# A change to a kernel

A Trainium2 kernel in raw Bass. Each change is traced through the code before it is run; then its result is given, and at the end why.

## The inputs

From the reference program:

~~~python
kernel_name = 'mk_gnn_resnorm_d2_gnn_r16_554ca6'
~~~

The reference program's inputs, by name, type and shape:

~~~text
x: float32 [6250, 256]
src: int32 [100000]
dst: int32 [100000]
edge_type_3: int32 [100000]
node_type_4: int32 [6250]
L0_gnn_W: float32 [256, 256]
L1_gnn_W_Q: float32 [3, 4, 8, 32, 32]
L1_gnn_W_K: float32 [3, 4, 8, 32, 32]
L1_gnn_W_V: float32 [3, 4, 8, 32, 32]
L1_gnn_W_E: float32 [3, 3, 8, 32, 32]
L1_gnn_mu: float32 [3, 8, 3]
L1_gnn_Wo: float32 [3, 256, 256]
L1_gnn_bo: float32 [3, 256]
L1_gnn_ln1_g: float32 [3, 256]
L1_gnn_ln1_b: float32 [3, 256]
L1_gnn_ln2_g: float32 [3, 256]
L1_gnn_ln2_b: float32 [3, 256]
L1_gnn_w1: float32 [3, 256, 1024]
L1_gnn_b1: float32 [3, 1024]
L1_gnn_w2: float32 [3, 1024, 256]
L1_gnn_b2: float32 [3, 256]
L1_gnn_out_g: float32 [256]
L1_gnn_out_b: float32 [256]
~~~

## The kernel

This version passes the check below. Parts that the changes do not touch are left out, as marked.

~~~python
import concourse.bass as bass
from concourse import mybir
from contextlib import ExitStack
F32 = mybir.dt.float32
I32 = mybir.dt.int32
BF16 = mybir.dt.bfloat16
U8 = mybir.dt.uint8
ALU = mybir.AluOpType
ACT = mybir.ActivationFunctionType
AX = mybir.AxisListType
PE_ENGINE = mybir.EngineType.PE
DVE_ENGINE = mybir.EngineType.DVE
ACT_ENGINE = mybir.EngineType.Activation
P = 128
N, E, D = 6250, 100000, 256
LAYERS, HEADS, HD = 3, 8, 32
NODE_TYPES, EDGE_TYPES = 4, 3
HIDDEN = 4 * D
WINDOWS = 50
# ... lines 20 to 23 left out
TILES = 16
DUOS = TILES // 2
NT = 832
BLOCKS = NT // TILES
PAIRS = NT // 2
RING = 16
# ... lines 30 to 33 left out
TURN_BANKS, IOTA_BANK = 2, 2
assert E // P + WINDOWS <= NT and N <= TYPE_STEP and NPAD < NOWHERE and NT % (2 * TILES) == 0 and TURNS % 2 == 0 and ROUNDS == TURNS
CHUNKS = -(-(NT + 1) // P)
# ... lines 37 to 42 left out
UROW = HEADS * UHEAD
# ... lines 44 to 48 left out
MARKS = CHUNKS * P // TILES
LOT = 8
LOT_DUOS = LOT // 2
# ... lines 52 to 60 left out
def need(eng, sem, value):
    if isinstance(value, int) and value <= 0:
        return
    eng.wait_ge(sem, value)
# ... lines 65 to 69 left out
def end_phase(nc, sems):
    engines = (nc.sync, nc.scalar, nc.vector, nc.tensor)
    for k, s in enumerate(sems):
# ... lines 73 to 85 left out
def reciprocal_sqrt(v, value, root, bits, half, done, count):
    at = [count]
    def then(inst):
        at[0] += 1
        inst.then_inc(done, 1)
        v.wait_ge(done, at[0])
# ... lines 92 to 99 left out
def constants(nc, g):
    with ExitStack() as ctx:
# ... lines 102 to 108 left out
        loaded = ctx.enter_context(nc.semaphore("const_loaded"))
        turned = ctx.enter_context(nc.semaphore("const_turned"))
        whole = N // P
        with nc.Block() as block:
# ... lines 113 to 120 left out
            def _(t):
                t.wait_ge(made, 6)
                t.wait_ge(masks, 3)
                t.transpose(g.ps[:, 0, 0:WINDOWS], type_rows_f[:], g.ident[0:WINDOWS, 0:WINDOWS]).then_inc(turned, 1)
            @block.gpsimd
            def _(pool):
                nc.gpsimd.memset(g.ident[:], 0.0).then_inc(made, 1)
# ... lines 128 to 131 left out
                nc.gpsimd.affine_select(out=g.tile_hot[:], in_=g.tile_hot[:], compare_op=ALU.is_ge, fill=0.0,
                                        base=0, pattern=[[-HEADS, TILES]], channel_multiplier=1).then_inc(made, 1)
# ... lines 134 to 138 left out
                nc.gpsimd.iota(diff[:], [[-1, P]], P, 1).then_inc(made, 1)
            @block.vector
            def _(v):
# ... lines 142 to 147 left out
                v.tensor_single_scalar(diff[:], diff[:], HEADS - 1, ALU.bitwise_and).then_inc(masks, 1)
                v.wait_ge(masks, 1)
                v.tensor_single_scalar(g.same_head[:], diff[:], 0, ALU.is_equal).then_inc(masks, 1)
                v.tensor_scalar(g.minus_ident[:], g.ident[:], -1.0, None, ALU.mult)
                v.tensor_copy(g.ident_b[:], g.ident[:])
# ... lines 153 to 157 left out
                for k in range(NODE_TYPES):
                    v.tensor_scalar(g.type_hot[:, :, k], type_col[:], float(k), None, ALU.is_equal)
        end_phase(nc, [made, masks, cleared, loaded, turned])
def index_tiles(nc, g):
    with ExitStack() as ctx:
        def sb(name, shape, dt=F32):
            return ctx.enter_context(nc.sbuf_tensor(name, shape, dt))
        def sem(name):
            s = ctx.enter_context(nc.semaphore(name))
            sems.append(s)
            return s
        sems = []
# ... lines 170 to 178 stand in the diff
        limit_col = sb("ix_limit_col", [P, 1])
        tile_iota = sb("ix_tile_iota", [P, CHUNKS])
        low = sb("ix_low", [P, CHUNKS, WINDOWS])
        first = sb("ix_first", [P, 1])
        probe = sb("ix_probe", [P, 1], I32)
        probed_rows = sb("ix_probed_rows", [P, P], I32)
# ... lines 185 to 187 left out
        end_col = sb("ix_end_col", [P, 1])
        end_diag = sb("ix_end_diag", [P, WINDOWS])
        work = sb("ix_work", [P, 12, WINDOWS])
        ints = sb("ix_ints", [P, WINDOWS], I32)
        mask = sb("ix_mask", [P, CHUNKS, WINDOWS])
# ... lines 193 to 199 stand in the diff
        listed = sb("ix_listed", [P, CHUNKS, 2 * P])
# ... lines 201 to 224 stand in the diff
        low_ready, low_counted, probe_ready, probed, end_ready, end_spread = (
            sem("ix_low_ready"), sem("ix_low_counted"), sem("ix_probe_ready"), g.probed, sem("ix_end_ready"),
            sem("ix_end_spread"))
        vec, base_ready, wdiag_ready, wrow_spread, wrow_copied = (
            sem("ix_vec"), sem("ix_base_ready"), sem("ix_wdiag_ready"), sem("ix_wrow_spread"), sem("ix_wrow_copied"))
# ... lines 230 to 244 stand in the diff
        tail = E // P - full * P
        rest = E % P
        with nc.Block() as block:
            @block.sync
            def _(sp):
                for a, src in enumerate((g.dst, g.src, g.edge_type)):
                    done = loaded if a == 0 else loaded_rest
                    sp.dma_start(raw[:, a, 0:full, :], src[0:full * P * P].rearrange("(c s e) -> s c e", c=full, s=P)).then_inc(done, 16)
                    if a == 0:
                        sp.wait_ge(cleared, 2)
                    sp.dma_start(raw[0:tail, a, full, :], src[full * P * P:E - rest].rearrange("(s e) -> s e", e=P)).then_inc(done, 16)
                    sp.dma_start(raw[tail:tail + 1, a, full, 0:rest], src[E - rest:E].rearrange("(s e) -> s e", s=1)).then_inc(done, 16)
                sp.wait_ge(loaded, 48)
                sp.dma_start(g.dst_d.rearrange("(c s) e -> s c e", s=P), raw[:, 0]).then_inc(rowed, 16)
                sp.wait_ge(packed, 1)
                sp.dma_start(g.pack_d[:, 0:P].rearrange("(c s) e -> s c e", s=P), pack[:]).then_inc(tabled, 16)
                sp.dma_start(g.pack_d[0:P - 1, P:2 * P], pack[1:P, 0, :]).then_inc(tabled, 16)
                sp.dma_start(g.pack_d[P - 1:(CHUNKS - 1) * P + P - 1, P:2 * P].rearrange("(c s) e -> s c e", s=P),
                             pack[:, 1:CHUNKS, :]).then_inc(tabled, 16)
# ... lines 264 to 275 left out
                sp.dma_start(g.key_d.rearrange("(c p) e -> p c e", p=P), key_row[:]).then_inc(stored, 16)
# ... lines 277 to 279 left out
            def _(pool):
                nc.gpsimd.iota(raw[:, 1, full, :], [[1, P]], 0, 0).then_inc(cleared, 1)
                nc.gpsimd.iota(limit_row[:], [[P, WINDOWS]], P, 0, allow_small_or_imprecise_dtypes=True)
                nc.gpsimd.iota(limit_col[:], [[0, 1]], P, P, allow_small_or_imprecise_dtypes=True)
                nc.gpsimd.iota(tile_iota[:], [[P, CHUNKS]], 0, 1, allow_small_or_imprecise_dtypes=True).then_inc(iotas, 1)
                pool.wait_ge(rowed, 16)
                pool.wait_ge(probe_ready, 1)
                nc.gpsimd.indirect_dma_start(probed_rows[:], None, g.dst_d, bass.IndirectOffsetOnAxis(probe[:], 0)).then_inc(probed, 16)
                pool.wait_ge(tabled, 48)
                pool.wait_ge(base_ready, 1)
# ... lines 290 to 296 stand in the diff
                    for j in range(2):
                        fetch_source(nc, g, n, j, g.idx_x[:, 2 * n + j:2 * n + j + 1])
            @block.tensor
            def _(t):
                t.wait_ge(low_ready, 1)
                for c in range(CHUNKS):
                    mm = t.matmul(ps[0:WINDOWS, 0, K_COL], low[:, c, :], g.ones[:, 0:1], start=c == 0, stop=c == CHUNKS - 1)
                mm.then_inc(low_counted, 1)
# ... lines 305 to 307 left out
                for c in range(CHUNKS):
                    mm = t.matmul(ps[:, 4 + c // 4, (c % 4) * P:(c % 4 + 1) * P], g.ones[:], wdiag[:, c, :], start=True, stop=True)
                mm.then_inc(wrow_spread, 1)
                for c in range(CHUNKS):
                    t.wait_ge(place_ready, c + 1)
# ... lines 313 to 341 stand in the diff
                    tr.then_inc(idx_turned, 1)
            @block.scalar
# ... lines 344 to 354 stand in the diff
                act.wait_ge(x_in, 16 * (-(-whole // (2 * CHUNK)) + 1))
                act.wait_ge(scales_ready, 1)
                for k in range(1, WINDOWS // CHUNK, 2):
                    for w in range(k * CHUNK, (k + 1) * CHUNK):
                        d = act.activation(x_rows[:, w, :], x_rows[:, w, :], ACT.Copy, scale=g.dis[:, w:w + 1])
                    d.then_inc(scaled_too, 1)
                act.wait_ge(idx_turned, 2)
                act.copy(g.idx_kv[:, 0:512], ps[:, 2, :])
                act.copy(g.idx_kv[:, 512:NT], ps[:, 3, 0:NT - 512])
            @block.vector
            def _(v):
                steps = [0]
                def then(inst):
                    steps[0] += 1
                    inst.then_inc(vec, 1)
                    v.wait_ge(vec, steps[0])
# ... lines 371 to 382 stand in the diff
                shape = [P, CHUNKS, WINDOWS]
                v.tensor_tensor(low[:], sample_f[:, :, None].to_broadcast(shape), limit_row[:, None, :].to_broadcast(shape),
                                ALU.is_lt).then_inc(low_ready, 1)
                v.tensor_single_scalar(low_bits[:], raw[:, 0], P - 1, ALU.bitwise_and)
                v.wait_ge(loaded_rest, 96)
                then(v.scalar_tensor_tensor(out=pack[:], in0=raw[:, 2], scalar=float(TYPE_STEP), in1=raw[:, 1], op0=ALU.mult, op1=ALU.add))
                v.scalar_tensor_tensor(out=pack[:], in0=pack[:], scalar=float(P), in1=low_bits[:], op0=ALU.mult, op1=ALU.add).then_inc(packed, 1)
# ... lines 390 to 396 left out
                then(v.scalar_tensor_tensor(out=end_col[:], in0=first[:], scalar=float(P), in1=count_col[:], op0=ALU.mult, op1=ALU.add))
                v.tensor_scalar(end_diag[:], g.ident[:, 0:WINDOWS], end_col[:], None, ALU.mult).then_inc(end_ready, 1)
# ... lines 399 to 421 left out
                v.tensor_single_scalar(base_row[:], base[:], 7, ALU.arith_shift_right).then_inc(base_ready, 1)
# ... lines 423 to 427 left out
                v.tensor_scalar(tv[:, WIN_P], tv[:, WIN], float(P), None, ALU.mult)
                then(v.tensor_scalar(tv[:, BEYOND], tile_iota[:], float(NT), None, ALU.is_ge))
                then(v.tensor_tensor(tv[:, WIN_NEXT], tv[:, WIN], tv[:, BEYOND], ALU.add))
                for c in range(CHUNKS):
                    d = v.tensor_scalar(wdiag[:, c, :], g.ident[:], tv[:, WIN_NEXT, c:c + 1], None, ALU.mult)
                d.then_inc(wdiag_ready, 1)
                for c in range(CHUNKS):
                    v.tensor_scalar(spare[:, c, :], g.iota[:], tv[:, LIVE, c:c + 1], float(4 * P), ALU.is_ge, ALU.mult)
                v.wait_ge(listed_in, 16 * CHUNKS)
                for k, shift in enumerate(SHIFTS):
                    width = P + shift - 1
                    then(v.copy_predicated(listed[:, :, 0:width], shift_bits[:, k, :, None].to_broadcast([P, CHUNKS, width]),
                                           listed[:, :, shift:shift + width]))
                then(v.tensor_copy(unpacked[:], listed[:, :, 0:P]))
                then(v.tensor_single_scalar(low_bits[:], unpacked[:], P - 1, ALU.bitwise_and))
                for c in range(CHUNKS):
                    v.tensor_tensor(place[:, c, :], low_bits[:, c, :], spare[:, c, :], ALU.add).then_inc(place_ready, 1)
# ... lines 445 to 476 stand in the diff
                then(v.tensor_scalar(work[:, SAFE], work[:, DEG], 1.0, None, ALU.max))
                reciprocal_sqrt(v, work[:, SAFE], work[:, ROOT], ints[:], work[:, HALF], vec, steps[0])
                steps[0] += RSQRT_SIGNALS
                v.scalar_tensor_tensor(out=g.dis[:], in0=work[:, DEG], scalar=0.0, in1=work[:, ROOT],
                                       op0=ALU.is_gt, op1=ALU.mult).then_inc(scales_ready, 1)
                v.wait_ge(scales_ready, 1)
                v.wait_ge(x_in, 16 * (-(-whole // (2 * CHUNK)) + 1))
                for k in range(0, WINDOWS // CHUNK, 2):
                    rows = x_rows[:, k * CHUNK:(k + 1) * CHUNK, :]
                    v.tensor_tensor(rows, rows, g.dis[:, k * CHUNK:(k + 1) * CHUNK, None].to_broadcast([P, CHUNK, D]),
                                    ALU.mult).then_inc(scaled, 1)
                then(v.tensor_tensor(spare[:], place[:], tv[:, WIN_P, :, None].to_broadcast([P, CHUNKS, P]), ALU.add))
                then(v.scalar_tensor_tensor(out=key_row[:], in0=spare[:], scalar=1.0, in1=valid[:], op0=ALU.add, op1=ALU.mult))
                v.tensor_scalar(key_row[:], key_row[:], -1.0, None, ALU.add).then_inc(key_row_ready, 1)
                v.memset(g.before[:, 0:1], 1.0)
                v.tensor_scalar(g.before[:, 1:BLOCKS], wrow[:, TILES - 1:NT - 1:TILES], -float(P), 1.0, ALU.mult, ALU.add)
                OWN, NEXT, LAST = range(3)
                def banks(of):
# ... lines 495 to 552 left out
                then(v.tensor_scalar(marks[:, START_W], marks[:, START_W], 1.0, None, ALU.add))
                then(v.scalar_tensor_tensor(out=marks[:, END_W], in0=marks[:, START_W], scalar=-float(ZERO_ROW),
                                            in1=marks[:, GOES_ON], op0=ALU.add, op1=ALU.mult))
                pairs = g.tab[0:1, 0:2 * BLOCKS].rearrange("p (b c) -> p b c", c=2)
                v.tensor_scalar(pairs[:, :, 0], marks[0:1, START_W, 0:BLOCKS], float(UROW), None, ALU.mult)
                v.tensor_scalar(pairs[:, :, 1], marks[0:1, END_W, 0:BLOCKS], float(ZERO_ROW), float(UROW), ALU.add, ALU.mult)
                first_bank = SUM_BANK * 512
                own, following, previous = bank_row[:, OWN], bank_row[:, NEXT], bank_row[:, LAST]
                banks(wrow[:])
# ... lines 562 to 565 left out
                then(v.memset(row_tmp[:], 0.0))
                banks(stretch)
                table(g.tab, LOTS, WORDS, 32, 0, 2 * LAG_Q, wrow, UROW, 2 * UROW)
                table(g.tab, LOTS, WORDS, 32, LOT, 2 * LAG_SUM, own, 512, first_bank)
                table(g.tab, LOTS, WORDS, 32, 2 * LOT, 2 * LAG_SUM, following, 512, first_bank)
# ... lines 571 to 577 stand in the diff
        bass.IndirectOffsetOnAxis(index, 0)).then_inc(g.landed[k], 16)
def gather_tiles(nc, pool, idx, used, fetch, first=0):
    for n in range(first, PAIRS):
        for sem in used:
            need_apart(pool, sem, n - RING + 1)
        for j in range(2):
            fetch(n % RING, j, idx[:, 2 * n + j:2 * n + j + 1])
GCN_EVAC = 3
BRING = 4
def gcn_edges(nc, g):
    with ExitStack() as ctx:
        def sb(name, shape, dt=F32):
            return ctx.enter_context(nc.sbuf_tensor(name, shape, dt))
        def sem(name):
            s = ctx.enter_context(nc.semaphore(name))
            sems.append(s)
            return s
        sems = []
        rows = g.gcn_rows
        hot = sb("gc_hot", [P, RING, 2, P])
# ... lines 598 to 619 left out
        with nc.Block() as block:
            @block.sync
            def _(sp):
                def load_keys(i):
                    for b in range(2):
                        tiles = g.key_d[bass.ds(2 * TILES * i + TILES * b, TILES), :]
                        sp.dma_start(kt[:, b, :], tiles[:, None, :].to_broadcast([TILES, HEADS, P])).then_inc(keys_in[b], 16)
# ... lines 627 to 634 left out
                def turn(i, last=False):
                    store_hots(i, 0)
                    need_apart(sp, rec_ready, i + 1)
                    sp.dma_start(g.rec_d[bass.ds(2 * i, 2)].rearrange("b p r -> p b r"), rec[:]).then_inc(stored, 16)
# ... lines 639 to 656 left out
            def _(act):
                def evacuate(n, j, words, w):
                    source, dest = flat[:, bass.ds(words[w], D)], g.sums[:, bass.ds(words[LOT + w], D)]
# ... lines 660 to 663 left out
                    act.copy(dest, source).then_inc(evacuated, 1)
                def turn(i, last=False):
                    for k in range(2 if last else RING):
# ... lines 667 to 672 left out
                        if not last:
# ... lines 674 to 678 left out
                            act.copy(hot_b[:, k % BRING], hot[:, k]).then_inc(hot_b_made, 1)
                            act.copy(hot8[:, b, u, :], hot[:, k].rearrange("p j n -> p (j n)")).then_inc(hot8_made, 1)
# ... lines 681 to 688 left out
            def _(t):
# ... lines 690 to 693 left out
                def turn(i):
                    for k in range(RING):
# ... lines 696 to 699 left out
                        at = [flat[:, bass.ds(words[2 * (k % LOT_DUOS) + j], D)] for j in range(2)]
# ... lines 701 to 705 left out
                        for j in range(2):
                            mm = t.matmul(g.ps[:, k % TURN_BANKS, j * P:(j + 1) * P], hot_b[:, k % BRING, j, :], g.ident_b[:],
                                          start=True, stop=True)
                        mm.then_inc(hot_b_turned, 1)
                        t.wait_ge(g.landed[k], 32 * i + 32)
                        for j in range(2):
                            mm = t.matmul(at[j], hot[:, k, j, :], rows[:, (2 * k + j) * D:(2 * k + j + 1) * D],
                                          start=False, stop=True, skip_group_check=True)
                            if j == 1:
                                mm.then_inc(summed, 1)
# ... lines 716 to 728 left out
            def _(v):
# ... lines 730 to 773 left out
                def make_hot(i, k):
                    n = RING * i + k
                    if k == 0:
                        need(v, hot_ready, n)
                        v.tensor_copy(place[:], g.minus_place[:, bass.ds(2 * RING * i, 2 * RING)]).then_inc(placed, 1)
# ... lines 779 to 781 left out
                    v.tensor_tensor(hot[:, k], minus_iota[:, None, :].to_broadcast([P, 2, P]),
                                    place[:, 2 * k:2 * k + 2, None].to_broadcast([P, 2, P]),
                                    ALU.is_equal).then_inc(hot_ready, 1)
                def copy_columns(i, k):
                    b, u = divmod(k, DUOS)
                    v.wait_ge(summed, RING * i + k + 1)
# ... lines 788 to 822 left out
def row_scales(v, s, rows, done, count):
# ... lines 824 to 827 left out
    of = slice(rows[0], rows[-1] + 1)
    v.wait_ge(done, count + 2)
    v.tensor_scalar(s.var[:, of], s.mom[:, of, 1], EPS, None, ALU.add).then_inc(done, 1)
# ... lines 831 to 885 left out
def gcn_nodes(nc, g):
    with ExitStack() as ctx:
        def sb(name, shape, dt=F32):
            return ctx.enter_context(nc.sbuf_tensor(name, shape, dt))
        def sem(name):
            s = ctx.enter_context(nc.semaphore(name))
            sems.append(s)
            return s
# ... lines 894 to 897 left out
        at = sb("gn_at", [P, 2, 2, 2, P])
# ... lines 899 to 901 left out
        scaled, turned, copied, mixed, added, vec, scales_ready, normed, normed_too, stored = (
            sem("gn_scaled"), sem("gn_turned"), sem("gn_copied"), sem("gn_mixed"), sem("gn_added"), sem("gn_vec"),
            sem("gn_scales_ready"), sem("gn_normed"), sem("gn_normed_too"), sem("gn_stored"))
        MIX_BANKS, PER_BATCH, LAG_NORM = 4, BATCH // 2, 7
        SHARED = STEPS - 3
        ps = g.ps
        pj = Projection(nc, g, 0, sb, sem, 6)
        pj.rows = lambda n, b: y[:, bass.ds(n, 1)].rearrange("p a c -> p (a c)")
        with nc.Block() as block:
            @block.sync
            def _(sp):
                sp.dma_start(w[:], g.gcn_w.rearrange("(c k) n -> k c n", c=2)).then_inc(w_in, 16)
                for k in range(BATCHES):
                    some = batch_of(k)
                    sp.dma_start(y[:, some[0]:some[-1] + 1], windows_in(g.x_d, some)).then_inc(x_in[k], 16)
                pj.load_weights(sp)
                for k in range(BATCHES):
                    some = batch_of(k)
# ... lines 920 to 922 left out
                    for dram in (g.x_d, g.x1_d):
                        sp.dma_start(windows_in(dram, some), y[:, some[0]:some[-1] + 1]).then_inc(stored, 16)
# ... lines 925 to 927 left out
            def _(t):
                def turn(n):
                    t.wait_ge(scaled, n + 1)
                    need(t, copied, n - 1)
                    for q in range(2 * windows_of(n)):
                        tr = t.transpose(ps[:, n % 2, q * P:(q + 1) * P], a[:, n % 2, q // 2, (q % 2) * P:(q % 2 + 1) * P],
                                         g.ident[:])
                    tr.then_inc(turned, 1)
                def mix(n):
                    t.wait_ge(copied, n + 1)
                    need(t, added, n - MIX_BANKS + 1)
                    for k in range(windows_of(n)):
                        for c in range(2):
                            mm = t.matmul(ps[:, 2 + n % MIX_BANKS, k * D:(k + 1) * D], at[:, n % 2, k, c, :], w[:, c, :],
                                          start=c == 0, stop=c == 1)
                    mm.then_inc(mixed, 1)
# ... lines 944 to 957 left out
            def _(act):
                def scale(n):
                    need(act, turned, n - 1)
                    for k, win in enumerate(step_of(n)):
                        d = act.activation(a[:, n % 2, k], g.sums[:, UROW * (win + 1):UROW * (win + 1) + D], ACT.Copy,
                                           scale=g.dis[:, win:win + 1])
                    d.then_inc(scaled, 1)
                def copy(n):
                    act.wait_ge(turned, n + 1)
                    need(act, mixed, n - 1)
                    width = 2 * windows_of(n) * P
                    act.copy(at[:, n % 2].rearrange("p w c n -> p (w c n)")[:, 0:width], ps[:, n % 2, 0:width]).then_inc(copied, 1)
                def normalize(n):
                    batch = n // PER_BATCH
                    act.wait_ge(scales_ready, batch + 1)
                    for win in step_of(n):
                        at_scale = win % BATCH
                        d = act.activation(y[:, win], y[:, win], ACT.Identity, bias=m.shift[:, batch % 2, at_scale:at_scale + 1],
                                           scale=m.rstd[:, batch % 2, at_scale:at_scale + 1])
# ... lines 977 to 1015 left out
            def _(v):
# ... lines 1017 to 1041 left out
                v.wait_ge(scales_ready, BATCHES)
# ... lines 1043 to 1051 left out
class Projection:
# ... lines 1053 to 1056 left out
        def sb(name, shape):
            return stage_sb(name + ("_next" if weight_bank == 3 else ""), shape)
# ... lines 1059 to 1077 left out
    def load_weights(self, sp):
        g, of = self.g, bass.ds(self.layer, 1)
        for t in range(NODE_TYPES):
            sp.dma_start(self.wk[t * HD:(t + 1) * HD, :, :], g.w_k[of, t].rearrange("a h d e -> (a d) h e")).then_inc(self.k_in, 16)
        sp.dma_start(self.we[:], g.w_e[of].rearrange("a t h m e -> (a m) t h e")).then_inc(self.k_in, 16)
        sp.dma_start(self.mu[:].rearrange("p h t -> p (h t)"),
                     g.mu[of].rearrange("a h t -> a (h t)").to_broadcast([P, HEADS * EDGE_TYPES])).then_inc(self.k_in, 16)
        for t in range(NODE_TYPES):
            rows = slice(t * HD, (t + 1) * HD)
            for dram, dest in ((g.w_q, self.w[rows, :, 0, :]), (g.w_v, self.w[rows, :, 1, :])):
                sp.dma_start(dest, dram[of, t].rearrange("a h d e -> (a d) h e")).then_inc(self.w_in, 16)
    def store_all(self, sp):
        g = self.g
        def store(i, both=True):
            for b in range(2 if both else 1):
                n = 2 * i + b
                sp.wait_ge(self.out_k, n + 1)
                rows = g.tab_d[:, bass.ds(P * n, P), :].rearrange("t p c -> p t c")
                sp.dma_start(rows[:, :, 0:D], self.ks[:, b].rearrange("p t h e -> p t (h e)")).then_inc(self.stored[b], 16)
# ... lines 1097 to 1105 left out
    def turn_weights(self, t):
        t.wait_ge(self.k_in, 16 * (NODE_TYPES + 2))
        for h in range(HEADS):
            tr = t.transpose(self.g.ps[0:HD, self.weight_bank + h // 4, (h % 4) * P:(h % 4 + 1) * P], self.wk[:, h, :], self.g.ident[:])
        tr.then_inc(self.kt_turned, 1)
    def mix_weights(self, t):
        t.wait_ge(self.kt_copied, 1)
        for h in range(HEADS):
            mm = t.matmul(self.g.ps[:, self.weight_bank + h // 4, (h % 4) * EDGE_TYPES * HD:(h % 4 + 1) * EDGE_TYPES * HD],
                          self.wkt[:, h, :], self.we[:, :, h, :], start=True, stop=True)
        mm.then_inc(self.w_mixed, 1)
    def turn(self, t, n, b):
        t.wait_ge(self.masked, n + 1)
        need(t, self.copied, n)
        for h in range(HEADS):
            tr = t.transpose(self.g.ps[:, h // 4, (h % 4) * P:(h % 4 + 1) * P],
                             self.xm[:, b, h].rearrange("p t d -> p (t d)"), self.g.ident[:])
        tr.then_inc(self.turned, 1)
    def mix(self, t, n, b):
# ... lines 1125 to 1127 left out
        for k, heads in enumerate(self.BANK_HEADS):
            for h in heads:
                mm = t.matmul(self.bank(b, k)[:, h - heads[0]], self.xmt[:, b, h, :], self.w[:, h], start=True, stop=True)
# ... lines 1131 to 1150 left out
    def copy(self, act, n, b):
        act.wait_ge(self.turned, n + 1)
        need(act, self.mixed, n - 1)
        act.copy(self.xmt[:, b].rearrange("p (k h) n -> p k (h n)", k=2), self.g.ps[:, 0:2, :]).then_inc(self.copied, 1)
# ... lines 1155 to 1205 left out
HRING = 4
WRING = 4
# ... lines 1208 to 1210 left out
class NodeWeights:
    def __init__(self, nc, ctx, tag):
        def sb(name, shape):
            return ctx.enter_context(nc.sbuf_tensor(name + tag, shape, F32))
# ... lines 1215 to 1218 left out
        self.rows = sb("nw_rows", [P, 6, D])
        self.loaded = ctx.enter_context(nc.semaphore("nw_loaded"))
def attention_edges(nc, g, layer, nw):
    with ExitStack() as ctx:
        def sb(name, shape, dt=F32):
            return ctx.enter_context(nc.sbuf_tensor(name + g.tag, shape, dt))
        def sem(name):
            s = ctx.enter_context(nc.semaphore(name))
            sems.append(s)
            return s
# ... lines 1229 to 1232 left out
        hot = sb("at_hot", [P, HRING, 2, P])
# ... lines 1234 to 1259 left out
        ps = g.ps
        flat = ps[:].rearrange("p b c -> p (b c)")
        SOFT_BANK, WEIGHT_BANK, Q_BANKS = 3, 2, 2
# ... lines 1263 to 1272 left out
        def steps(i, emit):
            for k in range(RING):
                def at(lag, k=k):
# ... lines 1276 to 1295 left out
        with nc.Block() as block:
# ... lines 1297 to 1340 left out
            def _(act):
                def evacuate(n, j, words, w, first_of_block=None):
                    source, dest = flat[:, bass.ds(words[w], UROW)], g.sums[:, bass.ds(words[LOT + w], UROW)]
# ... lines 1344 to 1391 left out
            def _(t):
# ... lines 1393 to 1396 left out
                def emit(k, at, i, words):
# ... lines 1398 to 1400 left out
                    if now := at(LAG_SUM):
# ... lines 1402 to 1408 left out
                        for j in range(2):
                            mm = t.matmul(own[j], hot[:, slot % HRING, j, :], wv[:, slot % WRING, j, :],
# ... lines 1411 to 1434 left out
                    if now := at(LAG_Q):
# ... lines 1436 to 1441 left out
                        for j in range(2):
                            mm = t.matmul(ps[:, slot % Q_BANKS, j * D:(j + 1) * D], hot_t[:, slot % HRING, j, :], q_rows[j],
# ... lines 1444 to 1570 left out
def attention_nodes(nc, g, layer, nw, following=None):
    with ExitStack() as ctx:
        def sb(name, shape, dt=F32):
            return ctx.enter_context(nc.sbuf_tensor(name + g.tag, shape, dt))
        def sem(name):
            s = ctx.enter_context(nc.semaphore(name))
            sems.append(s)
            return s
        sems = []
        wo, w1, w2, b1_row, rows, w_in = nw.wo, nw.w1, nw.w2, nw.b1_row, nw.rows, nw.loaded
# ... lines 1581 to 1583 left out
        some = sb("an_some", [P, 2, 2, HEADS])
        part = sb("an_part", [P, 2, 2, HEADS])
        a = sb("an_a", [P, 2, 2, D])
        at = sb("an_at", [P, 2, 2, P])
# ... lines 1588 to 1595 left out
        peeled, after = (4, 3) if last else (2, 2)
# ... lines 1597 to 1613 left out
        ps = g.ps
# ... lines 1615 to 1634 left out
        with nc.Block() as block:
# ... lines 1636 to 1672 left out
            def _(t):
# ... lines 1674 to 1676 left out
                def emit(n, b, i):
                    if real(n):
                        t.wait_ge(averaged, n + 1)
                        need(t, a_copied, n)
                        for q in range(2 * windows_of(n)):
                            tr = t.transpose(ps[:, 0, q * P:(q + 1) * P], a[:, b, q // 2, (q % 2) * P:(q % 2 + 1) * P], g.ident[:])
                        tr.then_inc(a_turned, 1)
                    if real(n - 2):
                        t.wait_ge(activated, HC * (n - 1) - 2)
                        need(t, vec2, CHAIN2 * (n - 3) + 1)
                        for w in range(windows_of(n - 2) if isinstance(n, int) else 2):
                            for c in range(HC):
                                if w == 0 and c == HC - 2:
                                    t.wait_ge(activated, HC * (n - 1))
                                mm = t.matmul(ps[:, 7, w * D:(w + 1) * D], ht[:, c, w * P:(w + 1) * P], w2[:, c, :],
                                              start=c == 0, stop=c == HC - 1)
                        mm.then_inc(fed, 1)
                    if real(n - 1):
# ... lines 1695 to 1697 left out
                        for c in range(2):
                            for w in range(wins):
                                q = 2 * c + w
                                tr = t.transpose(ps[:, 2, q * P:(q + 1) * P], x1[:, 1 - b, w, c * P:(c + 1) * P], g.ident[:])
                        tr.then_inc(x1_turned, 1)
                    if real(n):
                        t.wait_ge(a_copied, n + 1)
                        need(t, vec1, CHAIN1 * (n - 1) + 1)
                        for w in range(windows_of(n)):
                            for c in range(2):
                                mm = t.matmul(ps[:, 1, w * D:(w + 1) * D], at[:, w, c, :], wo[:, c, :], start=c == 0, stop=c == 1)
                        mm.then_inc(attended, 1)
                    if real(n - 1):
# ... lines 1711 to 1713 left out
                        for f in range(HC):
                            if f % 2 == 0:
                                need(t, activated, HC * (n - 2) + f + 2)
                            for c in range(2):
                                mm = t.matmul(ps[:, 3 + f // 2, (f % 2) * 2 * P:(f % 2 * 2 + wins) * P],
# ... lines 1719 to 1941 left out
        def sb(name, shape, dt=F32):
            return ctx.enter_context(nc.sbuf_tensor(name, shape, dt))
        g.ps = ctx.enter_context(nc.psum_tensor("ps", [P, 8, 512], F32))
        g.ident = sb("ident", [P, P])
        g.minus_ident = sb("minus_ident", [P, P])
        g.iota = sb("iota", [P, P])
# ... lines 1948 to 1961 left out
        with nc.sbuf_tensor("before", [P, BLOCKS], F32) as g.before, \
                nc.sbuf_tensor("minus_iota", [P, P], F32) as g.minus_iota, \
                nc.sbuf_tensor("minus_place", [P, CHUNKS * P], F32) as g.minus_place, \
# ... lines 1965 to 1996 left out
~~~

## The check

Each version is built for the chip and then run in the instruction-level simulator with its race detector on. The run must end, and the outputs must be finite and agree with the reference within bounds. A version can fail by a data race, a semaphore race, a deadlock, NaN or inf, wrong values, a read of memory that it has not written, or a refusal by the build. The simulator fills memory that was never written with NaN and refuses most reads of bytes that still belong to an earlier tile.

## Change 1, to the kernel above

~~~diff
--- before.py
+++ after.py
@@ -170,9 +170,13 @@
         lists = CHUNKS * P
         CHUNK = 5
         SHIFTS = (64, 32, 16, 8, 4, 2, 1)
-        HIST = 2 * TILES
+        HIGH, LOW = 32, 4
+        SETS = (range(0, 4), range(4, CHUNKS))
         raw = sb("ix_raw", [P, 3, CHUNKS, P], I32)
-        pack = sb("ix_pack", [P, CHUNKS, P])
+        MARK_WORDS = 9 * MARKS
+        room = sb("ix_room", [P, 7 * lists + MARK_WORDS])
+        pack, wdiag, kv_f, key_row = (room[:, k * lists:(k + 1) * lists].rearrange("p (c e) -> p c e", e=P) for k in range(4))
+        row_tmp = room[:, 4 * lists:5 * lists]
         low_bits = sb("ix_low_bits", [P, CHUNKS, P], I32)
         sample_f = sb("ix_sample_f", [P, CHUNKS])
         limit_row = sb("ix_limit_row", [P, WINDOWS])
@@ -193,7 +197,6 @@
         window_hot = sb("ix_window_hot", [P, CHUNKS, WINDOWS])
         tv = sb("ix_tile_values", [P, 8, CHUNKS])
         base = sb("ix_base", [P, CHUNKS], I32)
-        wdiag = sb("ix_wdiag", [P, CHUNKS, P])
         wrow = sb("ix_wrow", [P, CHUNKS * P])
         shift_bits = sb("ix_shift_bits", [P, len(SHIFTS), CHUNKS], I32)
         base_row = sb("ix_base_row", [P, CHUNKS], I32)
@@ -201,24 +204,22 @@
         unpacked = sb("ix_unpacked", [P, CHUNKS, P], I32)
         type_i = sb("ix_type_i", [P, CHUNKS, P], I32)
         src_f = sb("ix_src_f", [P, CHUNKS, P])
-        kv_f = sb("ix_kv_f", [P, CHUNKS, P])
         spare = sb("ix_spare", [P, CHUNKS, P])
         place = sb("ix_place", [P, CHUNKS, P])
         valid = sb("ix_valid", [P, CHUNKS, P])
-        key_row = sb("ix_key_row", [P, CHUNKS, P])
-        ones_b = sb("ix_ones_b", [P, 2], BF16)
-        hot = g.gcn_rows[:, 0:P * HIST].bitcast(BF16).rearrange("p (b n u) -> p b n u", b=2, n=P)
-        minus_nodes = g.gcn_rows[:, P * HIST:P * HIST * 3 // 2].bitcast(BF16).rearrange("p (n u) -> p n u", n=P)
-        minus_place_b = sb("ix_minus_place_b", [P, CHUNKS * P], BF16)
-        free = sb("ix_free", [P, 2 * CHUNKS * P + 9 * MARKS])
-        deg_cols = sb("ix_deg_cols", [P, CHUNKS * P])
-        deg_rows = g.gcn_rows[:, P * HIST * 3 // 2:P * HIST * 3 // 2 + CHUNKS * P]
+        part_b = sb("ix_part_b", [P, 2, lists], BF16)
+        place_i = raw[:].rearrange("p a c e -> p (a c e)")[:, 0:lists]
+        low_hot = raw[:].rearrange("p a c e -> p (a c e)")[:, lists:3 * lists].bitcast(BF16).rearrange("p (l t) -> p l t", l=LOW)
+        part_i = listed[:].rearrange("p c e -> p (c e)").bitcast(I32).rearrange("p (k t) -> p k t", k=2)
+        high_hots = (g.gcn_rows[:].bitcast(BF16).rearrange("p (c h s) -> p c h s", h=HIGH, s=P),
+                     room[:, 0:HIGH * 3 * P // 2].bitcast(BF16).rearrange("p (c h s) -> p c h s", h=HIGH, s=P))
+        counts = g.gcn_rows[:, 0:8 * P].rearrange("p (k l s) -> p k l s", k=2, l=LOW)
+        tile_degs = g.gcn_rows[:, 8 * P:16 * P].rearrange("p (k c h l) -> p k c h l", k=2, c=4, h=HIGH)
         row_int = low_bits[:].rearrange("p c e -> p (c e)")
         stretch, past = (listed[:].rearrange("p c e -> p (c e)")[:, k * lists:(k + 1) * lists] for k in range(2))
-        where = free[:, 0:2 * lists].rearrange("p (k t) -> p k t", k=2)
-        marks = free[:, 2 * lists:2 * lists + 9 * MARKS].rearrange("p (m b) -> p m b", m=9)
+        where = room[:, 5 * lists:7 * lists].rearrange("p (k t) -> p k t", k=2)
+        marks = room[:, 7 * lists:7 * lists + MARK_WORDS].rearrange("p (m b) -> p m b", m=9)
         bank_row = raw[:].rearrange("p a c e -> p a (c e)").bitcast(F32)
-        row_tmp = deg_cols
         cleared, iotas, loaded, loaded_rest, packed, tabled, rowed = (
             sem("ix_cleared"), sem("ix_iotas"), sem("ix_loaded"), sem("ix_loaded_rest"), sem("ix_packed"),
             sem("ix_tabled"), sem("ix_rowed"))
@@ -230,15 +231,29 @@
         listed_in, place_ready, place_turned, minus_ready, kv_ready, idx_turned = (
             g.listed_in, sem("ix_place_ready"), sem("ix_place_turned"), sem("ix_minus_ready"), sem("ix_kv_ready"),
             sem("ix_idx_turned"))
-        nodes_ready, hot_made, hot_used, degs_copied = (
-            sem("ix_nodes_ready"), sem("ix_hot_made"), sem("ix_hot_used"), sem("ix_degs_copied"))
-        deg_turned, deg_rows_ready, deg_ready, scales_ready = (
-            sem("ix_deg_turned"), sem("ix_deg_rows_ready"), sem("ix_deg_ready"), sem("ix_scales_ready"))
+        parted, low_made, high_made, counted, cut_out, cut_last = (
+            sem("ix_parted"), sem("ix_low_made"), sem("ix_high_made"), sem("ix_counted"), sem("ix_cut_out"),
+            sem("ix_cut_last"))
+        deg_turned, deg_rows_ready, deg_rows_last, deg_ready, scales_ready = (
+            sem("ix_deg_turned"), sem("ix_deg_rows_ready"), sem("ix_deg_rows_last"), sem("ix_deg_ready"),
+            sem("ix_scales_ready"))
         xs_stored, idx_x_ready = sem("ix_xs_stored"), sem("ix_idx_x_ready")
         x_in, scaled, scaled_too, key_row_ready, stored = (
             sem("ix_x_in"), sem("ix_scaled"), sem("ix_scaled_too"), sem("ix_key_row_ready"), sem("ix_stored"))
         ps = g.ps
         K_COL, END_AT, DEG_AT = slice(0, 1), slice(64, 64 + WINDOWS), slice(128, 128 + WINDOWS)
+        SET_BANK, TURN_BANK = (4, 0), (4, 5)
+        def tile_counts(k, tile):
+            at = SET_BANK[k] * 512 + tile * 4 * LOW
+            return ps[:].rearrange("p b c -> p (b c)")[0:len(SETS[k]) * HIGH, at:at + len(SETS[k]) * LOW]
+        def own_counts(k, c):
+            rows = slice(c * HIGH, (c + 1) * HIGH)
+            banks = ps[rows, SET_BANK[k]:SET_BANK[k] + 4, :].rearrange("p b (s u) -> p (b s) u", u=4 * LOW)
+            return (counts[rows, k].rearrange("p l s -> p s l"), banks[:, :, c * LOW:(c + 1) * LOW])
+        def turned_counts(k):
+            many = len(SETS[k])
+            source = ps[:, TURN_BANK[k], :].rearrange("p (l c h) -> p l c h", l=LOW, c=4)[:, :, 0:many, :]
+            return tile_degs[:, k, 0:many].rearrange("p c h l -> p l (c h)"), source.rearrange("p l c h -> p l (c h)")
         x_rows = g.sums[:, 0:WINDOWS * D].rearrange("p (w c) -> p w c", c=D)
         whole = N // P
         full = E // P // P
@@ -290,7 +305,6 @@
                 for c in range(CHUNKS):
                     nc.gpsimd.indirect_dma_start(listed[:, c, :], None, g.pack_d[0:E // P + 1, :],
                                                  bass.IndirectOffsetOnAxis(base_row[:, c:c + 1], 0)).then_inc(listed_in, 16)
-                pool.wait_ge(hot_used, NT // HIST)
                 pool.wait_ge(idx_x_ready, 1)
                 pool.wait_ge(xs_stored, 16 * (WINDOWS // CHUNK))
                 for n in range(AHEAD):
@@ -313,29 +327,34 @@
                     tr = t.transpose(ps[:, 2 + c // 4, (c % 4) * P:(c % 4 + 1) * P], place[:, c, :], g.ident[:])
                     if c in (3, CHUNKS - 1):
                         tr.then_inc(place_turned, 1)
-                def histogram(r, b):
-                    t.wait_ge(hot_made, r + 1)
-                    need(t, degs_copied, r - 1)
-                    for u in range(HIST):
-                        mm = t.matmul(ps[:, (1, 6)[b], u:u + 1], hot[:, b, :, u], ones_b[:, 0:1], start=True, stop=True)
-                    mm.then_inc(hot_used, 1)
-                histogram(0, 0)
-                histogram(1, 1)
-                with t.Fori(1, NT // HIST // 2) as i:
-                    histogram(2 * i, 0)
-                    histogram(2 * i + 1, 1)
-                t.wait_ge(degs_copied, NT // HIST)
+                t.wait_ge(minus_ready, 4)
+                t.wait_ge(parted, 2)
                 t.wait_ge(wrow_copied, 1)
+                t.wait_ge(low_made, 1)
+                for k, some in enumerate(SETS):
+                    t.wait_ge(high_made, k + 1)
+                    chunks = slice(some[0], some[-1] + 1)
+                    highs = high_hots[k].rearrange("p c h s -> p (c h) s")
+                    lows = low_hot.rearrange("p l (c s) -> p c l s", s=P)[:, chunks]
+                    for tile in range(P):
+                        mm = t.matmul(tile_counts(k, tile), highs[:, :, tile], lows[:, :, :, tile], start=True, stop=True)
+                    mm.then_inc(counted, 1)
+                for k, some in enumerate(SETS):
+                    t.wait_ge(cut_out, (4, 6)[k])
+                    if k == 1:
+                        t.wait_ge(cut_last, 1)
+                    rows = len(some) * HIGH
+                    for low_part in range(LOW):
+                        tr = t.transpose(ps[:, TURN_BANK[k], low_part * P:low_part * P + rows],
+                                         counts[0:rows, k, low_part, :], g.ident[0:rows, 0:rows])
+                    tr.then_inc(deg_turned, 1)
+                t.wait_ge(deg_rows_ready, 1)
+                t.wait_ge(deg_rows_last, 1)
                 for c in range(CHUNKS):
-                    tr = t.transpose(ps[:, 4 + c // 4, (c % 4) * P:(c % 4 + 1) * P], deg_cols[:, c * P:(c + 1) * P], g.ident[:])
-                tr.then_inc(deg_turned, 1)
-                t.wait_ge(deg_rows_ready, 1)
-                for c in range(CHUNKS):
-                    mm = t.matmul(ps[:, 0, DEG_AT], deg_rows[:, c * P:(c + 1) * P], window_hot[:, c, :],
+                    mm = t.matmul(ps[:, 0, DEG_AT], tile_degs[:, c // 4, c % 4].rearrange("p h l -> p (h l)"), window_hot[:, c, :],
                                   start=c == 0, stop=c == CHUNKS - 1)
                 mm.then_inc(deg_ready, 1)
                 t.wait_ge(kv_ready, 1)
-                t.wait_ge(minus_ready, 4)
                 for rows, bank in ((src_f, 6), (kv_f, 2)):
                     for c in range(CHUNKS):
                         tr = t.transpose(ps[:, bank + c // 4, (c % 4) * P:(c % 4 + 1) * P], rows[:, c, :], g.ident[:])
@@ -344,11 +363,15 @@
             def _(act):
                 for k, (start, stop) in enumerate(((0, 512), (512, lists))):
                     act.wait_ge(place_turned, k + 1)
-                    act.activation(minus_place_b[:, start:stop], ps[:, 2 + k, 0:stop - start], ACT.Copy, scale=-1.0).then_inc(minus_ready, 1)
-                    act.activation(g.minus_place[:, start:stop], ps[:, 2 + k, 0:stop - start], ACT.Copy, scale=-1.0).then_inc(minus_ready, 1)
+                    act.activation(g.minus_place[:, start:stop], ps[:, 2 + k, 0:stop - start], ACT.Copy, scale=-1.0).then_inc(minus_ready, 2)
+                act.wait_ge(counted, 1)
+                for c in range(4):
+                    act.copy(*own_counts(0, c)).then_inc(cut_out, 1)
+                act.wait_ge(counted, 2)
+                for c in range(2):
+                    act.copy(*own_counts(1, c)).then_inc(cut_out, 1)
                 act.wait_ge(deg_turned, 1)
-                act.copy(deg_rows[:, 0:512], ps[:, 4, :])
-                act.copy(deg_rows[:, 512:lists], ps[:, 5, 0:lists - 512]).then_inc(deg_rows_ready, 1)
+                act.copy(*turned_counts(0)).then_inc(deg_rows_ready, 1)
                 act.wait_ge(idx_turned, 1)
                 act.copy(g.idx_x[:, 0:512], ps[:, 6, :])
                 act.copy(g.idx_x[:, 512:NT], ps[:, 7, 0:NT - 512]).then_inc(idx_x_ready, 1)
@@ -371,12 +394,9 @@
                 v.memset(raw[:, 0, full, :], NOWHERE)
                 v.memset(raw[:, 2, full, :], 0).then_inc(cleared, 1)
                 v.memset(first[:], 0.0)
-                v.memset(ones_b[:], 1.0)
                 v.memset(g.tab[:], 0)
                 v.memset(g.gcn_tab[:], 0)
-                v.memset(deg_cols[:], 0.0)
                 v.tensor_scalar(g.minus_iota[:], g.iota[:], -1.0, None, ALU.mult)
-                v.tensor_scalar(minus_nodes, g.iota[:, :, None].to_broadcast([P, P, HIST]), -1.0, None, ALU.mult).then_inc(nodes_ready, 1)
                 v.wait_ge(iotas, 1)
                 v.wait_ge(loaded, 48)
                 then(v.tensor_copy(sample_f[:], raw[:, 0, :, 0]))
@@ -445,32 +465,34 @@
                 v.wait_ge(wrow_spread, 1)
                 v.tensor_copy(wrow[:], ps[:, 4:6, :].rearrange("p b c -> p (b c)")[:, 0:lists]).then_inc(wrow_copied, 1)
                 v.wait_ge(wrow_copied, 1)
-                def hots(r, b):
-                    need(v, hot_used, r - 1)
-                    tiles = minus_place_b[:, bass.ds(HIST * r, HIST)]
-                    v.tensor_tensor(hot[:, b], tiles[:, None, :].to_broadcast([P, P, HIST]), minus_nodes,
-                                    ALU.is_equal).then_inc(hot_made, 1)
-                def degs(r, b):
-                    v.wait_ge(hot_used, r + 1)
-                    v.tensor_copy(deg_cols[:, bass.ds(HIST * r, HIST)], ps[:, (1, 6)[b], 0:HIST]).then_inc(degs_copied, 1)
-                v.wait_ge(minus_ready, 4)
-                v.wait_ge(nodes_ready, 1)
-                hots(0, 0)
-                hots(1, 1)
-                degs(0, 0)
-                with v.Fori(1, NT // HIST // 2) as i:
-                    hots(2 * i, 0)
-                    degs(2 * i - 1, 1)
-                    hots(2 * i + 1, 1)
-                    degs(2 * i, 0)
-                degs(NT // HIST - 1, 1)
+                for k, (start, stop) in enumerate(((0, 512), (512, lists))):
+                    v.wait_ge(place_turned, k + 1)
+                    v.tensor_copy(place_i[:, start:stop], ps[:, 2 + k, 0:stop - start]).then_inc(parted, 1)
+                v.wait_ge(parted, 2)
+                v.tensor_single_scalar(part_i[:, 0], place_i, LOW - 1, ALU.bitwise_and).then_inc(parted, 1)
+                v.tensor_single_scalar(part_i[:, 1], place_i, LOW.bit_length() - 1, ALU.arith_shift_right).then_inc(parted, 1)
+                v.wait_ge(parted, 4)
+                v.tensor_copy(part_b[:], part_i).then_inc(parted, 1)
+                v.wait_ge(parted, 5)
+                for low_part in range(LOW):
+                    d = v.tensor_single_scalar(low_hot[:, low_part], part_b[:, 0], float(low_part), ALU.is_equal)
+                d.then_inc(low_made, 1)
+                for k, some in enumerate(SETS):
+                    of = slice(some[0] * P, (some[-1] + 1) * P)
+                    for high in range(HIGH):
+                        d = v.tensor_single_scalar(high_hots[k][:, :, high], part_b[:, 1, of].rearrange("p (c s) -> p c s", s=P), float(high), ALU.is_equal)
+                    d.then_inc(high_made, 1)
                 v.tensor_scalar(valid[:], place[:], float(P), None, ALU.is_lt)
                 then(v.tensor_single_scalar(unpacked[:], unpacked[:], 7, ALU.arith_shift_right))
                 v.tensor_single_scalar(type_i[:], unpacked[:], TYPE_STEP.bit_length() - 1, ALU.arith_shift_right)
                 then(v.tensor_single_scalar(low_bits[:], unpacked[:], TYPE_STEP - 1, ALU.bitwise_and))
                 then(v.tensor_copy(src_f[:], low_bits[:]))
+                v.wait_ge(counted, 2)
+                v.tensor_copy(*own_counts(1, 2)).then_inc(cut_last, 1)
                 v.scalar_tensor_tensor(out=kv_f[:], in0=type_i[:], scalar=float(FILLED * P), in1=src_f[:], op0=ALU.mult,
                                        op1=ALU.add).then_inc(kv_ready, 1)
+                v.wait_ge(deg_turned, 2)
+                v.tensor_copy(*turned_counts(1)).then_inc(deg_rows_last, 1)
                 DEG, SAFE, ROOT, HALF = 7, 8, 9, 10
                 v.wait_ge(deg_ready, 1)
                 then(v.tensor_copy(work[:, DEG], ps[:, 0, DEG_AT]))
@@ -571,7 +593,7 @@
                 table(g.tab, LOTS, WORDS, 64, 0, LAG_EVAC, previous, 512, first_bank)
                 table(g.tab, LOTS, WORDS, 64, LOT, LAG_EVAC, where[:, 0], UROW, UNREAD_ROW * UROW)
         end_phase(nc, sems)
-AHEAD = 10
+AHEAD = RING
 def fetch_source(nc, g, k, j, index):
     nc.gpsimd.indirect_dma_start(
         g.gcn_rows[:, (2 * k + j) * D:(2 * k + j + 1) * D], None, g.xs_d,
~~~

### Trace

1. The hunks, in order.
- `room` (7·896+504 = 6776 words) now holds `pack`, `wdiag`, `row_tmp` and others. `HIGH`=32, `LOW`=4, `SETS` = chunks 0-3 and 4-6.
- `wdiag` loses its own tensor.
- New names: `part_b`; `place_i` and `low_hot` on `raw`; `part_i` on `listed`; `high_hots` on `gcn_rows` and `room`; `counts` and `tile_degs` on `gcn_rows`.
- New semaphores: `parted`, `low_made`, `high_made`, `counted`, `cut_out`, `cut_last`, `deg_rows_last`. `SET_BANK`=(4,0), `TURN_BANK`=(4,5).
- Pool drops its `hot_used` wait.
- TensorE gets 2×128 count matmuls, 8 transposes and a new degree matmul.
- ScalarE makes one activation per place bank (+2 on `minus_ready`), then the count copies.
- VectorE drops two memsets and `minus_nodes`.
- VectorE reads banks 2 and 3, builds the one-hots, copies counts, and drops `v.wait_ge(minus_ready, 4)`.
- `AHEAD` goes from 10 to 16.

2. Shapes. `CHUNKS` = ⌈833/128⌉ = 7, so `lists` = 896. `low_hot` is `raw` words 896..2687 = 3584 bf16 = 4×896. `part_i` is 1792 words = 2×896. `high_hots[1]` is `room` words 0..6143 = 3×32×128 bf16. The size of `gcn_rows` is left out; `fetch_source` indexes it up to (2·15+2)·256 = 8192 words, which is 4×32×128 bf16 and matches set 0. SBUF grows by about 450 words per partition, too little to sum.

3. Does `high_hots[1]` destroy live data? It covers `pack` (0..895), `wdiag` (896..1791), `kv_f`, `key_row`, `row_tmp` and `where` up to word 6143; `marks` starts at 6272.
- The three DMAs that read `pack` give `tabled` 48. Pool waits for that before the `listed` gathers, and VectorE waits `listed_in` 112.
- The `wdiag` matmuls end at `wrow_spread`, which VectorE waits for.
- `kv_f` is written after `v.wait_ge(counted, 2)`, and `key_row` and `row_tmp` come later in the same queue.
- The writes of `where` are left out.
The printed accesses are all ordered.

4. Aliases on `raw` and `listed`. `place_i` overwrites `raw[:, 0]`, whose DMA read ends at `rowed` 16; Pool waits for it before the gathers behind `listed_in`. `low_hot` overwrites `raw[:, 1:3]`, last read by the `then(...)` that writes `pack`. `part_i` overwrites `listed` after `then(v.tensor_copy(unpacked[:], ...))`. `parted` runs 1, 2, wait 2, then 3, 4, wait 4, then 5, wait 5. Every increment comes from the VectorE queue, so each wait value has one meaning.

5. Banks 2 and 3 after the place transposes. TensorE writes chunks 0-3 into bank 2 (`place_turned` 1) and chunks 4-6 into bank 3 (`place_turned` 2). ScalarE runs `act.wait_ge(place_turned, k + 1)`, then `act.activation(g.minus_place[:, start:stop], ps[:, 2 + k, 0:stop - start], ...)`. The new VectorE loop runs `v.wait_ge(place_turned, k + 1)`, then `v.tensor_copy(place_i[:, start:stop], ps[:, 2 + k, 0:stop - start])`. For k=0 both read bank 2, columns 0..511, all 128 partitions. For k=1 both read bank 3, columns 0..383.

Does anything order the two readers? VectorE's waits just before are `wrow_spread` and `wrow_copied`, and neither depends on ScalarE. These activations open ScalarE's block, and ScalarE never waits on `parted`. The old `v.wait_ge(minus_ready, 4)` is deleted. `t.wait_ge(minus_ready, 4)` and `t.wait_ge(parted, 2)` hold back only TensorE.

Both engines are released by the same increment, and VectorE has only the `wrow` copy between `place_ready` 7 and this wait. The Trainium skill, "PSUM — Partial Sum Buffer", states that two engines on one bank and quadrant at once raise `PSUM_COLLISION`, a ScalarE read against a VectorE read included. These two reads form an unordered bank conflict, on bank 2 and again on bank 3.

6. Count matmuls. For set 0, `at` = 2048 + 16·tile: tile 0 is 2048..2063 (bank 4), tile 64 is 3072 (bank 6), tile 127 is 4080..4095 (bank 7). The output is [128, 16]. For set 1, tile 0 is 0..11 and tile 127 is 2032..2043 (bank 3), with output [96, 12]. No output crosses a bank.
- Banks 4 and 5 are freed by `wrow_copied` 1; banks 2 and 3 by `minus_ready` 4 and `parted` 2.
- The reads of `K_COL` and `END_AT` in bank 0 are in lines left out.
- Each matmul has `start=True` and nothing accumulates, so clearing written-bits loses no data.
- Both operands are bf16 in SBUF, written before `low_made` and `high_made`.
- The Trainium skill does not say that a compute increment of 2 is refused; 2+2 meets the wait for 4.

7. Count copies. After `counted` 1, ScalarE reads banks 4-7, quadrant c, columns 4c..4c+3 of each 16, while TensorE writes banks 0-3. It writes `gcn_rows` words 0..511, over `high_hots[0]`, whose reads ended at `counted` 1. After `counted` 2, ScalarE reads partitions 0..63 of banks 0-3 and VectorE reads partitions 64..95. These are different quadrants, which the same page allows. The largest set-1 column read is 11, inside the 12 written.

8. Transposes and degrees. For k=0, `cut_out` 4 comes before the writes to bank 4. For k=1, `cut_out` 6 and `cut_last` 1 come before writes of 96 columns per low part into bank 5. ScalarE reads bank 4 at `deg_turned` 1 and VectorE reads bank 5 at `deg_turned` 2, taking only c<3, the written columns. `tile_degs` occupies words 1024..2047, apart from `counts`. The degree matmul reads (0,0)..(0,3) and (1,0)..(1,2), all written, after both ready signals. Its write to bank 0 follows `cut_out` 6 and `cut_last`. The later `src_f` (banks 6, 7) and `kv_f` (banks 2, 3) transposes stand behind the same waits.

9. Values. Column index h·4+l equals `place` for `place` < 128. Dead slots carry +512, so their high part is 128..159, exact in bf16 and matched by no `high` in 0..31. Tiles 832..895 were zeroed before and are now counted; their `LIVE` values are left out.

10. Pool. With `hot_used` gone, `idx_x_ready` remains. It follows `idx_turned` 1, raised by a transpose issued after the degree matmul. The Trainium skill, "TensorE: Matmul & The Clock Gate", states that matmuls finish in program order and that a transpose is a matmul. All 16 slots of `gcn_rows` are therefore free. `gather_tiles` from n=16 would need `used` ≥ 1; its call is left out.

11. Cycles of waits. VectorE raises `high_made` 2 before it waits `counted` 2, `cut_last` before `deg_turned` 2, and `deg_rows_last` before `deg_ready`. TensorE's `kv_ready` wait comes last and is met earlier. The chain runs through.

12. Weighing. The aliases, counts and shapes close on printed lines. The pair in step 5 stays open: ScalarE and VectorE read banks 2 and 3 with no semaphore between them, on every schedule, ahead of all other new work. The doubt is whether the detector treats read against read as a conflict, which the skill's rule says it is. The forecast is a data race by PSUM bank conflict on bank 2.

Verdict before the run: it fails with a data race (chance of passing: 27 in 100).

### Result

The version failed with a data race.

~~~text
PsumBankConflict: PSUM bank conflict (core 0): DVE READ(ps) and the earlier Activation READ(ps) both use PSUM bank 2, partitions 0-31, and nothing orders them: the earlier instruction is Activation instruction #1 and engine DVE is only synchronized with Activation instructions through #0.
Prior Instruction I-644 : ACT Activation out=[dt.float32@minus_place_set:[[896, 128], [1, 512]]] in=[dt.float32@ps_set+1024:[[4096, 128], [1, 512]], 0, -1, 0] func=ActivationFunctionType.Copy  update:S[ix_minus_ready]+=2
Current Instruction I-820 : DVE TensorCopy wait:S[ix_place_turned]>=1 out=[dt.int32@ix_raw_set:[[2688, 128], [1, 512]]] in=[dt.float32@ps_set+1024:[[4096, 128], [1, 512]]]  update:S[ix_parted]++1
~~~

## Trying a fix

Step 5 found this fault. The prior read is I-644, ScalarE's `minus_place` activation; the current one is I-820, VectorE's `place_i` copy, waiting only on `ix_place_turned`>=1. VectorE must wait for 2, then 4, of `minus_ready`, which also covers bank 3.

~~~diff
--- before.py
+++ after.py
@@ -468,4 +468,5 @@
                 for k, (start, stop) in enumerate(((0, 512), (512, lists))):
                     v.wait_ge(place_turned, k + 1)
+                    v.wait_ge(minus_ready, 2 * (k + 1))
                     v.tensor_copy(place_i[:, start:stop], ps[:, 2 + k, 0:stop - start]).then_inc(parted, 1)
                 v.wait_ge(parted, 2)
~~~

Each `place_i` copy now follows the activation on its own bank, since each activation adds 2 to `minus_ready`. No cycle arises: ScalarE waits only for `place_turned` before these activations, and TensorE raises that before its own wait. The printed count copies split banks by quadrant or sit behind `cut_out` and `cut_last`. The remaining risk is a second fault in left-out lines, such as the `LIVE` values, the writes of `where`, or the tables fed by `room`. Chance of passing: 77 in 100.

The patched version passed the check.

The run confirms that the added waits on `minus_ready` clear the conflict; the patched version was not run on a chip. The patch cures the fault and keeps the change, giving up the overlap of the two engines' reads of one bank. "VectorE must wait" is too strong: either order of the readers would do. Behind the same waits, VectorE could instead take the values from `g.minus_place` in SBUF, negated. The count copies do not "sit behind" `cut_out` and `cut_last`: they raise them, and the transposes into banks 4 and 5 wait for them.

## Why change 1 failed

The rule that decides the case comes from the Trainium skill, "PSUM — Partial Sum Buffer": two engines may not use one bank and quadrant at once, read against read included.

In the passing kernel ScalarE alone read the place values from these banks; VectorE took them from SBUF as `minus_place_b`.

On a chip the run would go wrong where the reads overlap: that page reports `PSUM_COLLISION`, status 1004 and wrong read data. A chip test was not run.

The trace in hindsight. Step 5 decided it and holds. The result settles the doubt of step 12: the detector counts read against read. The same gap on bank 3 is closed by the same repair line; that conflict alone was not run. Steps 2, 3, 6, 9 and 10 rested partly on left-out lines: the size of `gcn_rows`, the writes of `where`, the bank 0 reads, `LIVE` and the `gather_tiles` call. The patched version adds one wait line only, so those places, the increment of 2 and `AHEAD` = 16 pass in the simulator.

To carry over. When a change adds a second engine as reader of a PSUM bank, check that a semaphore orders the two readers on that bank and quadrant. Both waiting on the same TensorE increment orders neither against the other.
